# A change to a kernel

A Trainium2 kernel in Tile. Each change is traced through the code before it is run; then its result is given, and at the end why.

## The inputs

The reference program's inputs, by name, type and shape:

~~~text
x: float32 [32, 512, 64]
adj: float32 [512, 512]
L0_gnn_weight_self: float32 [64, 64]
L0_gnn_weight_neighbor: float32 [64, 64]
L0_gnn_bias: float32 [64]
L1_gnn_net_params: float32 [8192]
L2_gnn_W: float32 [64, 64]
L2_gnn_a: float32 [128]
L3_gnn_Wh: float32 [8, 64, 128]
L3_gnn_bh: float32 [8, 128]
L3_gnn_W_out: float32 [1024, 64]
L3_gnn_b_out: float32 [64]
~~~

## The kernel

This version passes the check below. Parts that the changes do not touch are left out, as marked.

~~~python
from contextlib import ExitStack
import concourse.bass as bass
import concourse.tile as tile
from concourse import mybir
from concourse.masks import make_identity
from concourse._compat import with_exitstack
F32 = mybir.dt.float32
AF = mybir.ActivationFunctionType
OP = mybir.AluOpType
AX = mybir.AxisListType
PSUM = bass.MemoryType.PSUM
P = 128
LN_EPS = 1e-5
GAT_NEG = -9000000000000000.0
FLOW_NEG = -1e16
BIG = 3.0e38
@with_exitstack
def fast_form(
    ctx: ExitStack,
    tc: tile.TileContext,
    x: bass.AP,
    adj: bass.AP,
# ... lines 23 to 34 left out
):
    nc = tc.nc
    B, N, F = x.shape
    C = N // P
    H, _, D = w_heads.shape
    G = min(8, B)
    NG = B // G
    F2 = 2 * F
    Q = P // 32
    const = ctx.enter_context(tc.tile_pool(name="const", bufs=1))
    xpool = ctx.enter_context(tc.tile_pool(name="xpool", bufs=1))
    tiny = ctx.enter_context(tc.tile_pool(name="tiny", bufs=4))
    ident = const.tile([P, P], F32, name="ident")
    make_identity(nc, ident)
    eps = const.tile([P, 1], F32, name="eps")
    nc.vector.memset(eps, LN_EPS)
    warm = tiny.tile([P, 1], F32, name="warm")
    nc.scalar.activation(warm, eps, AF.Sqrt)
    early = ctx.enter_context(tc.tile_pool(name="early", bufs=1))
    setup_ctx = ExitStack()
    setup = setup_ctx.enter_context(tc.tile_pool(name="setup", bufs=1))
    adj_p = setup.tile([P, C, C, P], F32, name="adj_p")
    adj_raw = setup.tile([P, C, N], F32, name="adj_raw", tag="raw")
    xs = [xpool.tile([P, G, C, F], F32, name=f"x{g}") for g in range(NG)]
    def load_x(g, k, step):
        nc.sync.dma_start(
            xs[g][:, k : k + step],
            x[g * G + k : g * G + k + step].rearrange("b (p c) f -> p b c f", c=C),
        )
# ... lines 64 to 66 left out
    def load_blockdiag(src, name):
        t = setup.tile([P, F2], F32, name=name)
        nc.vector.memset(t, 0.0)
        for k in range(2):
            nc.gpsimd.dma_start(t[k * F : (k + 1) * F, k * F : (k + 1) * F], src)
        return t
    ws2 = load_blockdiag(w_self, "ws2")
# ... lines 74 to 77 left out
    def load_row(src, name):
        t = setup.tile([P, F], F32, name=name)
        nc.gpsimd.dma_start(
            t, bass.AP(tensor=src.tensor, offset=src.offset, ap=[[0, P], [1, F]])
        )
        return t
    bias0_b = load_row(bias0, "bias0_b")
    a12 = const.tile([P, 2], F32, name="a12")
    b_out2 = const.tile([P, 1], F32, name="b_out2")
    wh_sb = const.tile([P, H, D], F32, name="wh_sb")
    for k in range(2):
        rows = slice(k * F, (k + 1) * F)
        nc.gpsimd.dma_start(a12[rows, :], a_gat.rearrange("(o f) -> f o", f=F))
        nc.gpsimd.dma_start(b_out2[rows, :], b_out.rearrange("(f o) -> f o", o=1))
        nc.sync.dma_start(wh_sb[rows], w_heads.rearrange("h f d -> f h d"))
    for k in range(4, G, 2):
# ... lines 94 to 96 left out
    wo_sb = const.tile([P, H, F], F32, name="wo_sb")
    nc.sync.dma_start(wo_sb, w_out.rearrange("(h d) f -> d h f", d=D))
    bh_raw = setup.tile([H, D], F32, name="bh_raw")
    nc.gpsimd.dma_start(bh_raw, b_heads)
    wgv = setup.tile([P, F + 1], F32, name="wgv")
    bh = const.tile([P, H], F32, name="bh")
    m2 = const.tile([P, H, F], F32, name="m2")
    bh01 = const.tile([P, H], F32, name="bh01")
    wa1 = setup.tile([P, P], F32, name="wa1")
    adj_t_ctx = ExitStack()
    adj_t_pool = adj_t_ctx.enter_context(tc.tile_pool(name="adjt", bufs=1))
    adj_t = adj_t_pool.tile([P, C, N], F32, name="adj_t")
    adj_f = adj_p.rearrange("p c k q -> p c (k q)")
    flow_neg = const.tile([P, C, N], F32, name="flow_neg")
    BC = B * C
    least = const.tile([P, BC + 1], F32, name="least")
    sound = const.tile([P, 2 + 2 * C], F32, name="sound")
    unsound = const.tile([1, 1], F32, name="unsound")
    least_out = const.tile([P, B // 2], F32, name="least_out")
    E_MAX = 5.0
    def masks():
        nc.vector.tensor_scalar(flow_neg, adj_f, 0.0, FLOW_NEG, op0=OP.is_equal, op1=OP.mult)
    root_d = const.tile([P, C], F32, name="root_d")
    urow = const.tile([P, N], F32, name="urow")
    def scales():
        own = tiny.tile([P, C], F32, name="own_edge")
# ... lines 123 to 130 left out
        root = tiny.tile([P, C], F32, name="root")
# ... lines 132 to 146 left out
    def judge_rows(c):
# ... lines 148 to 152 left out
        )
        nc.vector.tensor_tensor(t, t, adj_f[:, c], OP.subtract)
        nc.vector.scalar_tensor_tensor(t, t, -1.0, t, op0=OP.mult, op1=OP.max)
        nc.vector.scalar_tensor_tensor(
# ... lines 157 to 164 left out
    def halves(k):
        return slice(k * F, (k + 1) * F)
    def row_pair(name):
        return pairs_of[0].tile([P, 2, N], F32, name=name, tag="row")
    acc_of, pairs_of = [], []
    def acc(name, shape):
        return acc_of[0].tile(shape, F32, name=name, tag=acc_of[1])
    def judge():
        own = tiny.tile([P, 1], F32, name="own")
        nc.vector.tensor_reduce(own, sound, AX.X, OP.min)
        ps = acc("own_ps", [1, P])
        nc.tensor.transpose(ps, own, ident)
        nc.vector.tensor_reduce(unsound, ps, AX.X, OP.min)
        nc.vector.tensor_scalar(unsound, unsound, 0.0, None, op0=OP.is_equal)
    def order_adj():
        for c in range(C):
            (nc.vector.tensor_copy if c % 2 == 0 else nc.scalar.copy)(
                adj_p[:, c], adj_raw[:, c].rearrange("p (q k) -> p k q", k=C)
            )
    def transpose_adj(ps):
        for k in range(C):
            pt = ps.tile([P, N], F32, name="pt", tag="ps")
            for c in range(C):
                nc.tensor.transpose(pt[:, c * P : (c + 1) * P], adj_p[:, c, k, :], ident)
            nc.scalar.copy(adj_t[:, k, :], pt)
    def gat_weights():
# ... lines 191 to 196 left out
        wa = setup.tile([P, 2], F32, name="wa")
# ... lines 198 to 200 left out
        size = tiny.tile([P, 2], F32, name="size")
# ... lines 202 to 208 left out
    def flow_weights():
        whT = pairs_of[0].tile([P, H, 2, F], F32, name="whT", tag="row")
# ... lines 211 to 233 left out
    def pair_transpose(ps_pool, sb_tile, h, tag, evac, ps_tag="ps"):
        pt = ps_pool.tile([P, N], F32, name=f"{tag}_ps", tag=ps_tag)
        for c in range(C):
            nc.tensor.transpose(pt[:, c * P : (c + 1) * P], h[:, c], ident)
        t = sb_tile(tag)
        evac(t, pt)
        return t
    LATE = 7
    ROOM = 6
    tops = [const.tile([P, 32], F32, name=f"top{i}") for i in range(2)]
    for t in tops:
        nc.gpsimd.memset(t, 0.0)
    ones = const.tile([P, 32], F32, name="ones32")
    nc.gpsimd.memset(ones, 1.0)
    class Pair:
        def begin(self):
            self.p = {}
            self.top = tops[0]
            tops.append(tops.pop(0))
        def features(self, step):
            pass
        def make_hx(self):
            pass
        def make_g(self):
            pass
        def make_gs(self):
            pass
        def judge_product(self):
            pass
        def make_v(self):
            pass
        def y_pe(self):
            pass
        def y_act(self):
            pass
        def y_dve(self):
            pass
        def back(self):
            pass
        def back_dve(self):
            pass
        def back_pool(self):
            pass
        def store(self):
            pass
        def scores(self, r):
            g, x = self.terms()
            ps = ps_s.tile([P, 2, N], F32, name="s_ps", tag="s")
            self.s_ps[r] = ps
            for k in range(2):
                nc.tensor.matmul(
                    ps[:, k], lhsT=g[halves(k), r * P : (r + 1) * P], rhs=x[halves(k), :],
                    start=True, stop=True,
                )
        def maxima(self, r):
            if r == 0:
                self.begin()
            ps = self.s_ps.pop(r)
            self.p[r] = pbuf.tile([P, 2, N], F32, name="p_att")
            for k in range(2):
                at = k * C + r
                nc.vector.tensor_tensor_reduce(
                    out=self.p[r][:, k], in0=ps[:, k], in1=flow_neg[:, r], scale=-1.0,
                    scalar=BIG, op0=OP.add, op1=OP.min, accum_out=self.top[:, at : at + 1],
                )
        def spread_out(self):
            t = tiny.tile([P, 32], F32, name="top_t")
            nc.vector.transpose(t, self.top)
            self.top_row = dram.tile([2 * C, P], F32, name="top_row")
            for q in range(Q):
                nc.sync.dma_start(
                    self.top_row[:, q * 32 : (q + 1) * 32], t[q * 32 : q * 32 + 2 * C, :]
                )
        def spread_in(self):
            self.topb = wk.tile([P, 2, N], F32, name="topb")
            nc.sync.dma_start(
                self.topb.rearrange("p k n -> p (k n)"),
                self.top_row.rearrange("(o r) p -> o (r p)", o=1).to_broadcast([P, 2 * N]),
            )
        def shift(self, r):
            nc.gpsimd.tensor_tensor(self.p[r], self.p[r], self.topb, OP.subtract)
        def exps(self, r):
            to = self.p[r]
            if r % 2:
                to = self.joined = ps_s.tile([P, 2, N], F32, name="e_ps", tag="s")
            nc.scalar.activation(to, self.p[r], AF.Exp, scale=-1.0)
        def join(self, r):
            nc.vector.tensor_tensor(self.p[r], self.joined, self.p[r - 1], OP.add)
        def values(self, j):
            if j == 0:
                self.av = ps_v.tile([P, N], F32, name="av")
            for k in range(2):
                nc.tensor.matmul(
                    self.av[halves(k), :],
                    lhsT=self.v(k, j) if j % 2 else self.less_next(k, j),
                    rhs=self.p[j][:, k],
                    start=(j == 0), stop=(j == C - 1),
                )
        def totals(self):
            ps = ps_m.tile([P, N], F32, name="tot_ps", tag="m")
            for e in range(2):
                for k in range(2):
                    q = (2 * k + e) * 32
                    nc.tensor.matmul(
                        ps[q : q + 32, :], lhsT=ones, rhs=self.p[2 * e + 1][:, k],
                        start=True, stop=True,
                    )
            self.tot = wk.tile([P, N], F32, name="tot", bufs=1)
            self.parts = tiny.tile([P, 2, 8], F32, name="parts")
            nc.scalar.copy(self.tot, ps)
        def totals_out(self, e, queue):
            rows = self.tot.rearrange("(k e r) n -> k e r n", k=2, e=2)
            queue.dma_start(
                self.parts[:, e], rows[:, e, 0].rearrange("k (g i) -> k g i", i=8)
            )
        def recips(self):
            self.rec = tiny.tile([P, 8], F32, name="rec_flow")
            nc.vector.tensor_reduce(
                self.rec, self.parts.rearrange("p e i -> p i e"), AX.X, OP.add
            )
            nc.vector.reciprocal(self.rec, self.rec)
        def recips_out(self):
            self.rec_row = dram.tile([2, N], F32, name="rec_row")
            nc.sync.dma_start(
                self.rec_row.rearrange("k (g i) -> (k g) i", i=8), self.rec
            )
        def recips_in(self):
            self.recb = wk.tile([P, N], F32, name="recb")
            for k in range(2):
                nc.sync.dma_start(
                    self.recb[halves(k), :], self.rec_row[k : k + 1, :].to_broadcast([F, N])
                )
        def normalize(self):
            self.o = wk.tile([P, N], F32, name="o_att")
            nc.vector.tensor_tensor(self.o, self.av, self.recb, OP.mult)
    class Heads(Pair):
# ... lines 370 to 374 left out
        def __init__(self, b, i):
            self.b, self.i = b, i
            self.s_ps = {}
        def features(self, step):
            b = self.b
            if self.i:
                return
            mean, rstd = (t[:, b % 2] for t in flow_stats[b // 2])
            if step == 0:
                less = tiny.tile([P, C], F32, name="less")
                nc.scalar.mul(less, mean, -1.0)
                h = Heads.hn[b] = early.tile([P, C, F], F32, name="hn3", bufs=5)
                for c in range(C):
                    nc.scalar.activation(
                        h[:, c], xs[b // G][:, b % G, c], AF.Relu, bias=less[:, c : c + 1],
                        scale=1.0,
                    )
            elif step == 1:
                h = Heads.hn[b]
                for c in range(C):
                    nc.scalar.mul(h[:, c], h[:, c], rstd[:, c : c + 1])
            elif step == 2:
                h = Heads.hn[b]
                hs = Heads.hs[b] = early.tile([P, C, 2, F], F32, name="hs3", bufs=2)
                for c in range(C):
                    nc.scalar.mul(
                        hs[:, c], h[:, c, None].to_broadcast([P, 2, F]), root_d[:, c : c + 1]
                    )
                d = Heads.hd[b] = early.tile([P, C // 2, F], F32, name="hd3", bufs=5)
                nc.gpsimd.tensor_tensor(d, h[:, 0::2], h[:, 1::2], OP.subtract)
            else:
                nc.vector.tensor_reduce(
                    least[:, b * C : (b + 1) * C], Heads.hn[b], AX.X, OP.max
                )
        def make_hx(self):
            if self.i == 0:
                Heads.hx[self.b] = pair_transpose(
                    acc_of[0], lambda n: early.tile([P, N], F32, name=n, bufs=4),
                    Heads.hs.pop(self.b), "hx", nc.scalar.copy, acc_of[1],
                )
        def make_g(self):
# ... lines 416 to 432 left out
            for k in range(2):
                u = self.pair[k]
                u.g = early.tile([P, N], F32, name="g", bufs=3)
                nc.scalar.copy(u.g, pss[k])
        def y_pe(self):
            self.y = []
            for k in range(2):
                ps = ps_m.tile([P, N], F32, name="y_ps", tag="m")
                nc.tensor.matmul(
                    ps, lhsT=wh_sb[halves(k), 2 * self.i + k, :], rhs=self.o[halves(k), :],
                    start=True, stop=True,
                )
                self.y.append(ps)
        def y_act(self):
            self.cat = row_pair("cat")
            for k in range(2):
                h = 2 * self.i + k
                nc.scalar.activation(
                    self.cat[:, k], self.y[k], AF.Identity, bias=bh01[:, h : h + 1], scale=0.01
                )
                Heads.cat[self.b, h] = self.cat[:, k]
        def y_dve(self):
            for k in range(2):
                h = 2 * self.i + k
                nc.vector.scalar_tensor_tensor(
                    self.cat[:, k], self.y[k], bh[:, h : h + 1], self.cat[:, k],
                    op0=OP.add, op1=OP.max,
                )
        def terms(self):
            return self.g, self.x
        def v(self, k, j):
            return self.hnv[:, j, :]
        def less_next(self, k, j):
            return self.hdv[:, j // 2]
    class Out(Pair):
        def __init__(self, b):
            self.b = b
            self.s_ps = {}
        def product(self, h):
            if h == 0:
                self.gps = ps_g.tile([P, N], F32, name="gT_ps")
            for k in range(2):
                nc.tensor.matmul(
                    self.gps[halves(k), :], lhsT=wo_sb[:, h, :],
                    rhs=Heads.cat.pop((self.b + k, h)),
                    start=(h == 0), stop=(h == H - 1),
                )
        def keep_product(self):
            self.gT = wk.tile([P, N], F32, name="gT", bufs=LATE + 1)
            nc.scalar.copy(self.gT, self.gps)
        def make_v(self):
            ps = ps_m.tile([P, C, P], F32, name="gV_ps", tag="m")
            for c in range(C):
                nc.tensor.transpose(ps[:, c], self.gT[:, c * P : (c + 1) * P], ident)
            self.gV = wk.tile([P, C, P], F32, name="gV", bufs=1)
            nc.scalar.copy(self.gV, ps)
            self.gD = wk.tile([P, C // 2, P], F32, name="gD", bufs=1)
            nc.vector.tensor_tensor(
                self.gD, ps[:, 0::2], self.gV[:, 1::2], OP.subtract
            )
        def make_gs(self):
            self.gs = wk.tile([P, N], F32, name="gs")
            nc.gpsimd.tensor_tensor(self.gs, self.gT, urow, OP.mult)
        def judge_product(self):
            nc.vector.tensor_reduce(
                least_out[:, self.b // 2 : self.b // 2 + 1], self.gT, AX.X, OP.min,
                apply_absolute_value=True,
            )
        def terms(self):
            return self.gs, self.gs
        def v(self, k, j):
            return self.gV[:, j, halves(k)]
        def less_next(self, k, j):
            return self.gD[:, j // 2, halves(k)]
        def y_act(self):
            nc.scalar.activation(self.o, self.o, AF.Identity, bias=b_out2, scale=1.0)
        def back(self):
            self.ps = ps_m.tile([P, C, 2, F], F32, name="back_ps", tag="m")
            for c in range(C):
                nc.tensor.transpose(self.ps[:, c], self.o[:, c * P : (c + 1) * P], ident)
            y = row_pair("y")
            self.y, self.w = (
                y[:, k].rearrange("p (c k f) -> p c k f", k=2, c=C) for k in range(2)
            )
            nc.scalar.activation(self.w, self.ps, AF.Copy, bias=-1.0, scale=0.01)
        def back_dve(self):
            nc.vector.scalar_tensor_tensor(
                self.y, self.ps, -1.0, self.w, op0=OP.add, op1=OP.max
            )
        def back_pool(self):
            for k in range(2):
                nc.gpsimd.tensor_tensor(
                    self.y[:, :, k], self.y[:, :, k],
                    xs[self.b // G][:, self.b % G + k], OP.add,
                )
        def store(self):
            for k in range(2):
                nc.sync.dma_start(
                    out[self.b + k].rearrange("(p c) f -> p c f", c=C), self.y[:, :, k]
                )
    def any_zero():
        def across(src, rows, name):
            ps = ps_m.tile([P, P], F32, name=name, tag="m")
            n = src.shape[0]
            nc.tensor.transpose(ps[:rows, :n], src, ident[:n, :n])
            return ps[:rows, :n]
        own = tiny.tile([P, 1], F32, name="own")
        nc.vector.tensor_reduce(own, least, AX.X, OP.min)
        two = tiny.tile([1, 2], F32, name="two")
        nc.vector.tensor_reduce(two[:, 0:1], across(own, 1, "own_ps"), AX.X, OP.min)
        best = tiny.tile([B // 2, 2], F32, name="best")
        nc.vector.tensor_reduce(
            best,
            across(least_out, B // 2, "out_ps").rearrange("b (k f) -> b k f", k=2),
            AX.X, OP.max,
        )
        worst = tiny.tile([B // 2, 1], F32, name="worst")
        nc.vector.tensor_reduce(worst, best, AX.X, OP.min)
        nc.vector.tensor_reduce(
            two[:, 1:2], across(worst, 1, "worst_ps"), AX.X, OP.min
        )
        flag = tiny.tile([1, 1], F32, name="flag")
        nc.vector.tensor_reduce(flag, two, AX.X, OP.min)
        nc.vector.scalar_tensor_tensor(
            again, flag, 0.0, unsound, op0=OP.is_equal, op1=OP.max
        )
    def planned(units, products):
        class Nothing:
            def __getattr__(self, name):
                return lambda *args: None
        nothing = Nothing()
        def period(t):
            def unit(lag):
                return units[t - lag] if 0 <= t - lag < len(units) else nothing
            now, ahead = unit(0), unit(-1)
            for r in range(2, C):
                now.scores(r)
            unit(3).recips_in()
            unit(1).shift(0)
            unit(1).exps(0)
            unit(2).totals()
            unit(2).totals_out(1, nc.scalar)
            u, h = products.get(t - 1, (None, 0))
            if u and h == H - 1:
                u.keep_product()
            unit(1).shift(2)
            unit(1).exps(2)
            for r in range(2, C):
                now.maxima(r)
            now.spread_out()
            unit(2).totals_out(0, nc.sync)
            now.spread_in()
            for r in range(2):
                ahead.scores(r)
            unit(4).y_pe()
            unit(4).y_act()
            unit(3).normalize()
            for r in range(2):
                ahead.maxima(r)
            unit(4).back()
            unit(4).y_dve()
            unit(4).back_dve()
            unit(1).shift(1)
            unit(1).exps(1)
            for j in range(C):
                unit(2).values(j)
            u, h = products.get(t, (None, 0))
            if u:
                u.product(h)
            unit(2).recips()
            unit(2).recips_out()
            unit(1).join(1)
            unit(1).shift(3)
            unit(1).exps(3)
            unit(5).back_pool()
            unit(-2).make_gs()
            unit(5).store()
            unit(1).join(3)
            unit(-3).features(3)
            unit(-2).judge_product()
            unit(1).make_v()
            unit(-4).make_hx()
            unit(-2).make_g()
            for step in range(3):
                for lag, odd in ((step - 7, 0), (step - 11, 1)):
                    u = unit(lag)
                    if getattr(u, "i", None) == 0 and u.b % 2 == odd:
                        u.features(step)
            if t == len(units):
                any_zero()
        return period
    flow = []
    due = []
    products = {}
    late = []
    for b in range(0, B, 2):
        out_unit = Out(b)
        for i in range(H // 2):
            pair = [Heads(b + k, i) for k in range(2)]
            for k in range(2):
# ... lines 633 to 635 left out
                if k:
                    for e in range(2):
                        products[len(flow) + 3 + e] = out_unit, 2 * i + e
                if due and len(flow) >= due[0][0]:
                    v = due.pop(0)[1]
                    (flow if v.b < B - 2 - 2 * LATE else late).append(v)
        due.append((len(flow) + LATE, out_unit))
    flow += late + [due.pop()[1]]
    assert not due and len(late) == LATE
    flow_period = planned(flow, products)
    flow_stats = [None] * (B // 2)
    with (
        tc.tile_pool(name="pairs_a", bufs=H + 3) as pairs,
        tc.tile_pool(name="ln_a", bufs=3) as lnp,
        tc.tile_pool(name="h_a", bufs=6) as hap,
        tc.tile_pool(name="work_a", bufs=2) as work,
        tc.tile_pool(name="ps_a", bufs=4, space=PSUM) as ps_t,
        tc.tile_pool(name="ps_o", bufs=2, space=PSUM) as ps_o,
        tc.tile_pool(name="ps_g", bufs=2, space=PSUM) as ps_g,
    ):
        M = B // 2
        def pair_of(i):
            b = 2 * i
            return xs[b // G][:, b % G : b % G + 2]
        def centre(to, i):
            x4 = pair_of(i)
            mean = tiny.tile([P, 2, C], F32, name="mean", bufs=B // 2 + 12)
            nc.vector.tensor_reduce(mean, x4, AX.X, OP.add)
            nc.vector.tensor_scalar(mean, mean, 1.0 / F, None, op0=OP.mult)
            nc.vector.tensor_tensor(
                to, x4, mean[:, :, :, None].to_broadcast([P, 2, C, F]), OP.subtract
            )
            return mean
        class Norm:
            def __init__(self, i):
                self.i = i
            def a(self):
                self.h = hap.tile([P, C, 2, F], F32, name="hn")
                self.hv = self.h.rearrange("p c k f -> p k c f")
                centre(self.hv, self.i)
            def square(self):
                self.sq = lnp.tile([P, 2, C, F], F32, name="sq")
                nc.scalar.activation(self.sq, self.hv, AF.Square)
            def relu(self):
                for k in range(2):
                    nc.vector.scalar_tensor_tensor(
                        self.hv[:, k], self.hv[:, k], 0.0,
                        self.rstd[:, k, :, None].to_broadcast([P, C, F]),
                        op0=OP.max, op1=OP.mult,
                    )
        class Spread:
            def __init__(self):
                self.var = tiny.tile([P, 4, 2, C], F32, name="var")
                self.norms = []
            def add(self, n):
                nc.vector.tensor_reduce(self.var[:, len(self.norms)], n.sq, AX.X, OP.add)
                self.norms.append(n)
            def root(self):
                self.m = len(self.norms)
                if self.m:
                    self.std = tiny.tile([P, 4, 2, C], F32, name="std")
                    nc.scalar.activation(
                        self.std[:, : self.m], self.var[:, : self.m], AF.Sqrt,
                        bias=eps, scale=1.0 / F,
                    )
            def turn(self):
                if self.m:
                    rstd = tiny.tile([P, 4, 2, C], F32, name="rstd", bufs=B // 2 + 9)
                    nc.vector.reciprocal(rstd[:, : self.m], self.std[:, : self.m])
                    for j, n in enumerate(self.norms):
                        n.rstd = rstd[:, j]
        def neighbours(lhs):
            p = ps_t.tile([P, N], F32, name="nt_ps", tag="ps")
            for k in range(C):
                nc.tensor.matmul(
                    p, lhsT=lhs(k), rhs=adj_t[:, k, :], start=(k == 0), stop=(k == C - 1)
                )
            return p
        def copied(p, tag):
            t = work.tile([P, N], F32, name=tag, bufs=1 + (tag == "nt1b"))
            nc.scalar.copy(t, p)
            return t
        def flipped(h, tag):
            return pair_transpose(
                ps_t, lambda n: work.tile([P, N], F32, name=n, bufs=1), h, tag,
                nc.scalar.copy,
            )
        def project(terms, tag):
            p = ps_o.tile([P, C, 2, F], F32, name=tag, tag="po")
            for c in range(C):
                for i, (t, w) in enumerate(terms):
                    nc.tensor.matmul(
                        p[:, c],
                        lhsT=t[:, c * P : (c + 1) * P],
                        rhs=w,
                        start=(i == 0),
                        stop=(i == len(terms) - 1),
                    )
            return p
        class Gat:
            def __init__(self, i, h):
                self.i, self.h = i, h
            def flip(self):
                self.ht = flipped(self.h, "ht2")
            def prepare(self):
                self.wh_ps = [
                    ps_t.tile([P, C, F + 1], F32, name="wh_ps", tag="ps") for b in range(2)
# ... lines 743 to 750 left out
                e1 = ps_t.tile([P, N], F32, name="e1_ps", tag="ps")
# ... lines 752 to 756 left out
                self.v = work.tile([P, 2 * C, F + 1], F32, name="v")
                self.q = tiny.tile([P, 2 * C], F32, name="q")
# ... lines 759 to 765 left out
            def weigh(self):
                for b in range(2):
                    v = self.v[:, b * C : (b + 1) * C]
                    nc.vector.tensor_tensor(
                        v[:, :, :F], self.wh_ps[b][:, :, :F],
                        v[:, :, F:].to_broadcast([P, C, F]), OP.mult,
                    )
            def scores(self, part):
                self.s = getattr(self, "s", []) + [row_pair("s") for b in range(C // 2)]
                for b in range(part * C, (part + 1) * C):
                    nc.vector.scalar_tensor_tensor(
                        self.s[b // 2][:, b % 2], self.c, self.q[:, b : b + 1],
                        mask_t[b // C][:, b % C], op0=OP.max, op1=OP.mult,
                    )
            def values(self, rows=range(C)):
                if 0 in rows:
                    self.acc = [
                        ps_g.tile([P, C, F + 1], F32, name="acc") for k in range(2)
                    ]
                for r in rows:
                    for b in range(2 * C):
                        for k in range(2):
                            nc.tensor.matmul(
                                self.acc[k][:, r],
                                lhsT=self.s[b // 2][halves(k), b % 2, r * P : (r + 1) * P],
                                rhs=self.v[halves(k), b],
                                start=(b == 0), stop=(b == 2 * C - 1),
                            )
            def end(self):
                self.read()
                self.rest()
            def read(self):
                rec = tiny.tile([P, 2, C], F32, name="rec")
                self.sq = o = work.tile([P, 2, C, F], F32, name="o")
                for k in range(2):
                    nc.vector.reciprocal(rec[:, k], self.acc[k][:, :, F])
                    nc.vector.tensor_tensor(
                        o[:, k], self.acc[k][:, :, :F],
                        rec[:, k, :, None].to_broadcast([P, C, F]), OP.mult,
                    )
            def rest(self):
                o = self.sq
                e = row_pair("e")[:, 0].rearrange("p (k c f) -> p k c f", k=2, c=C)
                nc.scalar.activation(e, o, AF.Exp)
                x4 = pair_of(self.i)
                nc.vector.scalar_tensor_tensor(x4, o, 0.0, x4, op0=OP.max, op1=OP.add)
                nc.vector.scalar_tensor_tensor(x4, e, 1.0, x4, op0=OP.min, op1=OP.add)
                self.mean = centre(o, self.i)
                nc.scalar.activation(o, o, AF.Square)
                ended.append(self)
        n0, n1, n2, gat = {}, {}, {}, {}
        ended = []
        nt1b, z, po0 = {}, {}, {}
        def make(store, i):
            if 0 <= i < M:
                store[i] = Norm(i)
                return store[i]
        acc_of[:] = ps_t, "ps"
        pairs_of[:] = [pairs]
        def start():
            n = make(n0, 0)
            n.a()
            n.square()
            s = Spread()
            s.add(n)
            s.root()
            s.turn()
            n.relu()
            order_adj()
            transpose_adj(ps_t)
        def ends(i):
            po = project([(nt1b.pop(i), wl2[1])], "po1b")
            x4 = pair_of(i)
            for k in range(2):
                nc.vector.scalar_tensor_tensor(
                    x4[:, k], po[:, :, k, :], 0.0, x4[:, k], op0=OP.max, op1=OP.add
                )
        def middle(nt1):
            po = project([(nt1, wl2[0])], "po1a")
            z = work.tile([P, C, F2], F32, name="z", bufs=1)
            nc.scalar.activation(z, po.rearrange("p c b f -> p c (b f)"), AF.Relu)
            return z
        def slot(k, more):
            l0, l1 = 0 <= k < M, 0 <= k - 2 < M
            if l0:
                x2 = pair_of(k).rearrange("p k c f -> p (k c) f")
                nc.gpsimd.tensor_tensor(
                    x2, x2, bias0_b[:, None, :].to_broadcast([P, 2 * C, F]), OP.add
                )
# ... lines 855 to 923 left out
        def fill(n):
            p = ps_t.tile([P, N], F32, name="fill_ps", tag="ps")
            for i in range(n):
                nc.tensor.matmul(p, lhsT=ident, rhs=adj_t[:, 0, :], start=True, stop=True)
# ... lines 928 to 1003 left out
        mask_t = [
            setup.tile([P, C, N], F32, name=f"mask{b}", tag=("raw", "mask")[b])
            for b in range(2)
        ]
        def edges():
            for b in range(2):
                for k in range(2):
                    blocks = mask_t[b][:, k::2]
                    nc.vector.tensor_scalar(
                        blocks[halves(k)], adj_t[halves(k), b * C // 2 : (b + 1) * C // 2],
                        0.0, None, op0=OP.is_gt,
                    )
                    nc.sync.dma_start(blocks[halves(1 - k)], blocks[halves(k)])
# ... lines 1017 to 1039 left out
    pairs_of[:] = [ctx.enter_context(tc.tile_pool(name="pairs_b", bufs=H - 2))]
    pbuf = ctx.enter_context(tc.tile_pool(name="pbuf", bufs=4 * C - 2))
    wk = ctx.enter_context(tc.tile_pool(name="work_b", bufs=2))
    dram = ctx.enter_context(
        tc.tile_pool(name="dram", bufs=4, space=bass.MemoryType.DRAM)
    )
    ps_s = ctx.enter_context(tc.tile_pool(name="ps_s", bufs=2, space=PSUM))
    ps_m = ctx.enter_context(tc.tile_pool(name="ps_m", bufs=2, space=PSUM))
    ps_g = ctx.enter_context(tc.tile_pool(name="ps_g", bufs=1, space=PSUM))
    ps_v = ctx.enter_context(tc.tile_pool(name="ps_v", bufs=1, space=PSUM))
# ... lines 1050 to 1058 left out
    ):
        for k in range(-1, len(flow) + ROOM):
            flow_period(k)
@with_exitstack
# ... lines 1063 to 1078 left out
):
    nc = tc.nc
    B, N, F = x.shape
    C = N // P
    H, _, D = w_heads.shape
    G = min(8, B)
    NG = B // G
    F2 = 2 * F
    const = ctx.enter_context(tc.tile_pool(name="const", bufs=1))
    xpool = ctx.enter_context(tc.tile_pool(name="xpool", bufs=1))
    tiny = ctx.enter_context(tc.tile_pool(name="tiny", bufs=4))
    adj_p = const.tile([P, C, C, P], F32, name="adj_p")
    setup_ctx = ExitStack()
    setup = setup_ctx.enter_context(tc.tile_pool(name="setup", bufs=1))
    adj_raw = setup.tile([P, C, N], F32, name="adj_raw")
    nc.sync.dma_start(adj_raw, adj.rearrange("(p c) m -> p c m", c=C))
    xs = []
    for g in range(NG):
        xg = xpool.tile([P, G, C, F], F32, name=f"x{g}")
# ... lines 1098 to 1100 left out
    def load_blockdiag(src, name):
        t = const.tile([P, F2], F32, name=name)
        nc.vector.memset(t, 0.0)
        for k in range(2):
            nc.gpsimd.dma_start(t[k * F : (k + 1) * F, k * F : (k + 1) * F], src)
        return t
    ws2 = load_blockdiag(w_self, "ws2")
# ... lines 1108 to 1111 left out
    def load_row(src, name):
        t = const.tile([P, F], F32, name=name)
        nc.gpsimd.dma_start(
            t, bass.AP(tensor=src.tensor, offset=src.offset, ap=[[0, P], [1, F]])
        )
        return t
    bias0_b = load_row(bias0, "bias0_b")
    b_out_b = load_row(b_out, "b_out_b")
    a1 = const.tile([P, 2], F32, name="a1")
    nc.vector.memset(a1, 0.0)
    a2 = const.tile([P, 1], F32, name="a2")
    wh_sb = const.tile([P, H, D], F32, name="wh_sb")
    for k in range(2):
        rows = slice(k * F, (k + 1) * F)
        nc.gpsimd.dma_start(a1[rows, k : k + 1], a_gat[0:F].rearrange("(f o) -> f o", o=1))
        nc.gpsimd.dma_start(a2[rows, :], a_gat[F : 2 * F].rearrange("(f o) -> f o", o=1))
        nc.gpsimd.dma_start(wh_sb[rows], w_heads.rearrange("h f d -> f h d"))
    wo_sb = const.tile([P, H, F], F32, name="wo_sb")
    nc.gpsimd.dma_start(wo_sb, w_out.rearrange("(h d) f -> d h f", d=D))
    bh_raw = setup.tile([H, D], F32, name="bh_raw")
    nc.gpsimd.dma_start(bh_raw, b_heads)
    ident = const.tile([P, P], F32, name="ident")
    make_identity(nc, ident)
    eps = const.tile([P, 1], F32, name="eps")
    nc.vector.memset(eps, LN_EPS)
    a2b = const.tile([P, P], F32, name="a2b")
# ... lines 1138 to 1141 left out
    wgT2 = const.tile([P, F2], F32, name="wgT2")
    bh = const.tile([P, H], F32, name="bh")
    adj_t_ctx = ExitStack()
    adj_t_pool = adj_t_ctx.enter_context(tc.tile_pool(name="adjt", bufs=1))
    adj_t = adj_t_pool.tile([P, C, N], F32, name="adj_t")
    with tc.tile_pool(name="ps_setup", bufs=2, space=PSUM) as ps:
        for k in range(C):
            pt = ps.tile([P, N], F32, name="pt")
# ... lines 1150 to 1152 left out
        pw = ps.tile([P, N], F32, name="pt")
        nc.tensor.transpose(pw[:, :P], wg2, ident)
        nc.vector.tensor_copy(wgT2, pw[:, :P])
        pb = ps.tile([P, N], F32, name="pt")
        nc.tensor.transpose(pb[:, :H], bh_raw, ident[:H, :H])
        nc.vector.tensor_copy(bh, pb[:, :H])
    def stats(pool, g):
# ... lines 1160 to 1162 left out
        mean = tiny.tile([P, nb], F32, name="mean", bufs=NG + 1)
        nc.vector.tensor_reduce(mean, x3, AX.X, OP.add)
        nc.vector.tensor_scalar(mean, mean, 1.0 / F, None, op0=OP.mult)
        sq = pool.tile([P, nb, F], F32, name="sq")
        nc.vector.tensor_tensor(
            sq, x3, mean[:, :, None].to_broadcast([P, nb, F]), OP.subtract
        )
        nc.gpsimd.tensor_tensor(sq, sq, sq, OP.mult)
        var = tiny.tile([P, nb], F32, name="var")
        nc.vector.tensor_reduce(var, sq, AX.X, OP.add)
        std = tiny.tile([P, nb], F32, name="std")
        nc.scalar.activation(std, var, AF.Sqrt, bias=eps, scale=1.0 / F)
        rstd = tiny.tile([P, nb], F32, name="rstd", bufs=NG + 1)
        nc.vector.reciprocal(rstd, std)
        return mean, rstd
    def norm(pool, g, j, st):
        mean, rstd = st
        h = pool.tile([P, C, 2, F], F32, name="hn")
        for k in range(2):
            b = 2 * j + k
            cols = slice(b * C, (b + 1) * C)
            nc.vector.tensor_tensor(
                h[:, :, k, :], xs[g][:, b],
                mean[:, cols, None].to_broadcast([P, C, F]), OP.subtract,
            )
            nc.vector.scalar_tensor_tensor(
# ... lines 1189 to 1192 left out
    def pair_transpose(ps_pool, sb_pool, h, tag, evac):
        pt = ps_pool.tile([P, N], F32, name=f"{tag}_ps", tag="ps")
        for c in range(C):
            nc.tensor.transpose(pt[:, c * P : (c + 1) * P], h[:, c], ident)
        t = sb_pool.tile([P, N], F32, name=tag)
        evac(t, pt)
        return t
    gat_stats = []
    with (
        tc.tile_pool(name="ln_a", bufs=2) as lnp,
        tc.tile_pool(name="h_a", bufs=G // 2 + 2) as hap,
        tc.tile_pool(name="work_a", bufs=3) as wk,
        tc.tile_pool(name="ps_a", bufs=4, space=PSUM) as ps_t,
        tc.tile_pool(name="ps_o", bufs=4, space=PSUM) as ps_o,
    ):
        def neighbours(lhs, tag):
            p = ps_t.tile([P, N], F32, name=f"{tag}_ps", tag="ps")
            for k in range(C):
                nc.tensor.matmul(
                    p, lhsT=lhs(k), rhs=adj_t[:, k, :], start=(k == 0), stop=(k == C - 1)
                )
            t = wk.tile([P, N], F32, name=tag)
            nc.scalar.copy(t, p)
            return t
        def project(terms, tag):
            p = ps_o.tile([P, C, 2, F], F32, name=tag, tag="po")
            for c in range(C):
                for i, (t, w) in enumerate(terms):
                    nc.tensor.matmul(
                        p[:, c],
                        lhsT=t[:, c * P : (c + 1) * P],
                        rhs=w,
                        start=(i == 0),
                        stop=(i == len(terms) - 1),
                    )
            return p
        for g in range(NG):
            xg = xs[g]
            st = stats(lnp, g)
            hs = [norm(hap, g, j, st) for j in range(G // 2)]
            nc.gpsimd.tensor_tensor(
                xg.rearrange("p b c f -> p (b c) f"),
                xg.rearrange("p b c f -> p (b c) f"),
# ... lines 1236 to 1247 left out
            for j in range(G // 2):
                h = norm(hap, g, j, st)
                nt = neighbours(lambda k: h[:, k], "nt1")
                for i, w in enumerate(wl2):
                    po = project([(nt, w)], f"po1_{i}")
                    if i < len(wl2) - 1:
                        z = wk.tile([P, C, F2], F32, name="z")
# ... lines 1255 to 1264 left out
    soft = ctx.enter_context(tc.tile_pool(name="soft", bufs=2))
    wk = ctx.enter_context(tc.tile_pool(name="work_b", bufs=2))
    ps_s = ctx.enter_context(tc.tile_pool(name="ps_s", bufs=2, space=PSUM))
    ps_t = ctx.enter_context(tc.tile_pool(name="ps_t", bufs=2, space=PSUM))
    ps_v = ctx.enter_context(tc.tile_pool(name="ps_v", bufs=2, space=PSUM))
    ps_p = ctx.enter_context(tc.tile_pool(name="ps_p", bufs=2, space=PSUM))
    cap_ctx = ExitStack()
    cap_pool = cap_ctx.enter_context(tc.tile_pool(name="cap", bufs=1))
    cap = cap_pool.tile([P, C, N], F32, name="cap")
    adj_f = adj_p.rearrange("p c k q -> p c (k q)")
    nc.vector.tensor_scalar(cap, adj_f, 0.0, GAT_NEG, op0=OP.is_le, op1=OP.mult)
    for r in range(C):
        capb = soft.tile([P, N], F32, name="t_att")
        nc.vector.tensor_scalar(capb, adj_f[:, r], 0.0, BIG, op0=OP.is_gt, op1=OP.mult)
        nc.vector.tensor_tensor(cap[:, r], cap[:, r], capb, OP.add)
    class Unit:
        wide = False
        def begin(self):
            self.p = soft.tile([P, C, N], F32, name="p_att", bufs=3)
            self.sum = tiny.tile([P, C], F32, name="sum_att")
            self.negmax = tiny.tile([P, C], F32, name="negmax")
        def exp(self, r, logits, sign):
            nc.scalar.activation(
                self.p[:, r, :],
                logits,
                AF.Exp,
                bias=self.negmax[:, r : r + 1],
                scale=sign,
                accum_out=self.sum[:, r : r + 1],
            )
        def normalize(self):
            rec = tiny.tile([P, C], F32, name="rec")
            nc.vector.reciprocal(rec, self.sum)
            for r in range(C):
                nc.gpsimd.tensor_scalar(
                    self.p[:, r, :], self.p[:, r, :], rec[:, r : r + 1], 1.0,
                    op0=OP.mult, op1=OP.mult,
                )
        def transpose(self, j):
            if j == 0:
                self.pt = soft.tile([P, C, N], F32, name="pt_att")
            ps = ps_t.tile([P, N], F32, name="pt_ps")
            for r in range(C):
                nc.tensor.transpose(
                    ps[:, r * P : (r + 1) * P], self.p[:, r, j * P : (j + 1) * P], ident
                )
            nc.scalar.copy(self.pt[:, j, :], ps)
        def values(self, j):
            if self.wide:
                if j == 0:
                    self.av = ps_v.tile([P, N], F32, name="av", tag="av")
                nc.tensor.matmul(
                    self.av, lhsT=self.v(j), rhs=self.pt[:, j, :],
                    start=(j == 0), stop=(j == C - 1),
                )
            elif j == C - 1:
                self.av = ps_v.tile([P, C, F], F32, name="av_n", tag="av")
                for c in range(C):
                    for k in range(C):
                        nc.tensor.matmul(
                            self.av[:, c, :],
                            lhsT=self.pt[:, k, c * P : (c + 1) * P],
                            rhs=self.v(k),
                            start=(k == 0),
                            stop=(k == C - 1),
                        )
            if j == C - 1:
                self.end()
    def flow_rows(u, r, lhsT, rhs):
        ps = ps_s.tile([P, N], F32, name="s_ps")
        nc.tensor.matmul(ps, lhsT=lhsT, rhs=rhs, start=True, stop=True)
        s = soft.tile([P, N], F32, name="s_att")
        nc.vector.tensor_tensor(s, ps, adj_f[:, r, :], OP.mult)
        t = soft.tile([P, N], F32, name="t_att")
        nc.vector.tensor_scalar(t, s, 0.0, FLOW_NEG, op0=OP.is_equal, op1=OP.mult)
        ns = soft.tile([P, N], F32, name="ns_att")
# ... lines 1341 to 1345 left out
    class Gat(Unit):
        pair = {}
        def __init__(self, b):
            self.b = b
        def prep(self):
            b = self.b
            k = b % 2
            if k == 0:
                h = norm(wk, b // G, (b % G) // 2, gat_stats[b // G])
                ht = pair_transpose(ps_p, wk, h, "ht2", nc.vector.tensor_copy)
                pw = ps_p.tile([P, N], F32, name="wht_ps", tag="ps")
                nc.tensor.matmul(pw, lhsT=wgT2, rhs=ht, start=True, stop=True)
                wht = wk.tile([P, N], F32, name="wht")
                nc.vector.tensor_copy(wht, pw)
                pv = ps_p.tile([P, C, F2], F32, name="wh_ps", tag="ps")
# ... lines 1361 to 1365 left out
                wh = wk.tile([P, C, F2], F32, name="wh2")
                nc.scalar.copy(wh, pv)
                pe = ps_p.tile([P, C, 2], F32, name="e1_ps", tag="ps")
# ... lines 1369 to 1373 left out
                e1 = tiny.tile([P, C, 2], F32, name="e1")
# ... lines 1375 to 1379 left out
            pe2 = ps_p.tile([P, N], F32, name="e2_ps", tag="ps")
            nc.tensor.matmul(pe2, lhsT=a2b[rows, :], rhs=q["wht"][rows, :], start=True, stop=True)
            self.e2 = wk.tile([P, N], F32, name="e2")
            nc.scalar.copy(self.e2, pe2)
        def front(self, r):
            if r == 0:
                self.begin()
            e = soft.tile([P, N], F32, name="s_att")
            nc.vector.tensor_scalar(e, self.e2, self.e1[:, r, self.k : self.k + 1], None, op0=OP.add)
            l = soft.tile([P, N], F32, name="t_att")
            nc.vector.scalar_tensor_tensor(l, e, 0.2, e, op0=OP.mult, op1=OP.max)
            m = soft.tile([P, N], F32, name="ns_att")
            nc.vector.tensor_tensor(m, l, cap[:, r, :], OP.min)
            nc.vector.tensor_reduce(self.negmax[:, r : r + 1], m, AX.X, OP.max, negate=True)
            self.exp(r, m, 1.0)
        def v(self, j):
            return self.wh[:, j, self.k * F : (self.k + 1) * F]
        def end(self):
            av = self.av
            lo = wk.tile([P, C, F], F32, name="lo")
            nc.vector.tensor_scalar(lo, av, 0.0, None, op0=OP.min)
            nc.scalar.activation(lo, lo, AF.Exp)
            nc.vector.scalar_tensor_tensor(lo, lo, -1.0, av, op0=OP.add, op1=OP.max)
            xb = xs[self.b // G][:, self.b % G]
            nc.vector.tensor_tensor(xb, xb, lo, OP.add)
    class Head(Unit):
# ... lines 1406 to 1408 left out
        def __init__(self, b, h):
            self.b, self.h = b, h
        def prep(self):
# ... lines 1412 to 1423 left out
            pt = ps_p.tile([P, N], F32, name="hT_ps", tag="ps")
            nc.tensor.matmul(pt, lhsT=w, rhs=hx, start=True, stop=True)
            self.hT = wk.tile([P, N], F32, name="hT", bufs=3)
            nc.vector.tensor_copy(self.hT, pt)
            pv = ps_p.tile([P, C, D], F32, name="hV_ps", tag="ps")
# ... lines 1429 to 1432 left out
            self.hV = wk.tile([P, C, D], F32, name="hV", bufs=4)
            nc.scalar.copy(self.hV, pv)
        def front(self, r):
            if r == 0:
                self.begin()
            flow_rows(self, r, self.hT[:, r * P : (r + 1) * P], self.hT)
        def v(self, j):
            return self.hV[:, j, :]
        def end(self):
            o = wk.tile([P, N], F32, name="o_att")
            nc.scalar.activation(o, self.av, AF.Identity, bias=bh[:, self.h : self.h + 1])
            cat = wk.tile([P, N], F32, name="cat", bufs=H + 5)
            nc.vector.scalar_tensor_tensor(cat, o, 0.01, o, op0=OP.mult, op1=OP.max)
            Head.cat[self.b].append(cat)
    class Out(Unit):
        def __init__(self, b):
            self.b = b
        def prep(self):
            cat = Head.cat[self.b]
            pt = ps_p.tile([F, N], F32, name="g_ps", tag="ps")
# ... lines 1453 to 1456 left out
            self.gT = wk.tile([F, N], F32, name="gT")
            nc.vector.tensor_copy(self.gT, pt)
            pv = ps_p.tile([P, C, F], F32, name="gV_ps", tag="ps")
            for c in range(C):
                nc.tensor.transpose(pv[:, c], self.gT[:, c * P : (c + 1) * P], ident[:F, :F])
            self.gV = wk.tile([P, C, F], F32, name="gV")
            nc.scalar.copy(self.gV, pv)
        def front(self, r):
            if r == 0:
                self.begin()
            flow_rows(self, r, self.gT[:, r * P : (r + 1) * P], self.gT)
        def v(self, j):
            return self.gV[:, j, :]
        def end(self):
            o = wk.tile([P, C, F], F32, name="o_out")
            nc.vector.tensor_tensor(
                o, self.av, b_out_b[:, None, :].to_broadcast([P, C, F]), OP.add
            )
            nc.vector.scalar_tensor_tensor(o, o, 0.01, o, op0=OP.mult, op1=OP.max)
            xb = xs[self.b // G][:, self.b % G]
            nc.vector.tensor_tensor(xb, xb, o, OP.add)
            nc.sync.dma_start(out[self.b].rearrange("(p c) f -> p c f", c=C), xb)
    LAG = 3
    def run(units):
        units = units + [None] * 3
        units[0].prep()
        for k in range(len(units) * C):
            i, r = divmod(k, C)
            if units[i]:
                units[i].front(r)
                if r == C - 1:
                    units[i].normalize()
            for back, step in ((C + LAG, "transpose"), (C + LAG + 1, "values")):
                if k >= back:
                    u, j = divmod(k - back, C)
                    if units[u]:
                        getattr(units[u], step)(j)
            if r == 1 and i + 1 < len(units) and units[i + 1]:
                units[i + 1].prep()
    run([Gat(b) for b in range(B)])
    cap_ctx.close()
    with tc.tile_pool(name="ln_c", bufs=1) as lnp:
# ... lines 1499 to 1507 left out
def gnn_stack_kernel(tc: tile.TileContext, *args: bass.AP):
    nc = tc.nc
    with tc.tile_pool(name="flag", bufs=1) as pool:
        again = pool.tile([1, 1], mybir.dt.int32, name="again")
        fast_form(tc, *args, again)
        with tc.If(nc.values_load(again[0:1, 0:1])):
            general_form(tc, *args)
_INS = [
# ... lines 1516 to 1521 left out
def kernel(**inputs):
# ... lines 1523 to 1529 left out
    for name in _INS:
        a = _np.ascontiguousarray(inputs[name])
        arrays[f"in_{name}_dram"] = a
        args.append(
            nc.dram_tensor(
# ... lines 1535 to 1538 left out
    args.append(nc.dram_tensor("out_0_dram", shape, _mybir.dt.float32, kind="ExternalOutput").ap())
# ... lines 1540 to 1544 left out
~~~

## The check

Each version is built for the chip and then run in the instruction-level simulator with its race detector on. The run must end, and the outputs must be finite and agree with the reference within bounds. A version can fail by a data race, a semaphore race, a deadlock, NaN or inf, wrong values, a read of memory that it has not written, or a refusal by the build. The simulator fills memory that was never written with NaN and refuses most reads of bytes that still belong to an earlier tile. Tile gives a tile its slot at its first write; tiles of one tag take their slots in the order in which the code first writes them, while other ready work may be reordered; a deadlock over slots is found when the kernel is built.

## Change 1, to the kernel above

~~~diff
--- before.py
+++ after.py
@@ -264,6 +264,8 @@
             pass
         def y_pe(self):
             pass
+        def bias(self):
+            pass
         def y_act(self):
             pass
         def y_dve(self):
@@ -310,8 +312,8 @@
                 self.topb.rearrange("p k n -> p (k n)"),
                 self.top_row.rearrange("(o r) p -> o (r p)", o=1).to_broadcast([P, 2 * N]),
             )
-        def shift(self, r):
-            nc.gpsimd.tensor_tensor(self.p[r], self.p[r], self.topb, OP.subtract)
+        def shift(self, r, engine):
+            engine.tensor_tensor(self.p[r], self.p[r], self.topb, OP.subtract)
         def exps(self, r):
             to = self.p[r]
             if r % 2:
@@ -504,7 +506,7 @@
             return self.gV[:, j, halves(k)]
         def less_next(self, k, j):
             return self.gD[:, j // 2, halves(k)]
-        def y_act(self):
+        def bias(self):
             nc.scalar.activation(self.o, self.o, AF.Identity, bias=b_out2, scale=1.0)
         def back(self):
             self.ps = ps_m.tile([P, C, 2, F], F32, name="back_ps", tag="m")
@@ -568,15 +570,19 @@
             for r in range(2, C):
                 now.scores(r)
             unit(3).recips_in()
-            unit(1).shift(0)
-            unit(1).exps(0)
+            unit(6).store()
+            unit(4).bias()
+            if t != 1:
+                unit(1).shift(0, nc.gpsimd)
+                unit(1).exps(0)
             unit(2).totals()
             unit(2).totals_out(1, nc.scalar)
             u, h = products.get(t - 1, (None, 0))
             if u and h == H - 1:
                 u.keep_product()
-            unit(1).shift(2)
-            unit(1).exps(2)
+            if t != 1:
+                unit(1).shift(2, nc.gpsimd)
+                unit(1).exps(2)
             for r in range(2, C):
                 now.maxima(r)
             now.spread_out()
@@ -589,11 +595,17 @@
             unit(3).normalize()
             for r in range(2):
                 ahead.maxima(r)
+            if t == 1:
+                for r in (0, 2, 1, 3):
+                    unit(1).shift(r, nc.vector)
+                    if r < 3:
+                        unit(1).exps(r)
             unit(4).back()
             unit(4).y_dve()
             unit(4).back_dve()
-            unit(1).shift(1)
-            unit(1).exps(1)
+            if t != 1:
+                unit(1).shift(1, nc.gpsimd)
+                unit(1).exps(1)
             for j in range(C):
                 unit(2).values(j)
             u, h = products.get(t, (None, 0))
@@ -602,11 +614,11 @@
             unit(2).recips()
             unit(2).recips_out()
             unit(1).join(1)
-            unit(1).shift(3)
+            if t != 1:
+                unit(1).shift(3, nc.gpsimd)
             unit(1).exps(3)
             unit(5).back_pool()
             unit(-2).make_gs()
-            unit(5).store()
             unit(1).join(3)
             unit(-3).features(3)
             unit(-2).judge_product()
@@ -618,7 +630,7 @@
                     u = unit(lag)
                     if getattr(u, "i", None) == 0 and u.b % 2 == odd:
                         u.features(step)
-            if t == len(units):
+            if t == len(units) + 1:
                 any_zero()
         return period
     flow = []
~~~

### Trace

1. Diff in order.
 - `Pair` gains a no-op `bias`.
 - `shift(self, r, engine)` takes the engine. It touches `p_att` tiles and `topb`.
 - `Out.y_act` is renamed `bias`. It works in place on `o_att` (work_b, 2 slots).
 - `period` head: `unit(6).store()` and `unit(4).bias()` are added, and shift/exps of r=0 and r=2 are guarded by `t != 1`.
 - After `ahead.maxima`, a branch for `t == 1` does all four shifts on `nc.vector` and exps 0, 2, 1. This touches pbuf, `topb` and the ps_s tag "s".
 - shift/exps of r=1 and shift of r=3 are guarded; `exps(3)` stays common.
 - `unit(5).store()` is removed. It touched `y` of tag "row".
 - `any_zero()` moves from t = len to t = len + 1. It touches the ps_m tag "m", `least`, `least_out` and `again`.

2. Names and signatures. Every printed call in `period` passes `(r, engine)`. For missing units, `Nothing.__getattr__` returns `lambda *args: None`, which takes two arguments. `unit(4).bias()` on a Heads unit reaches the no-op in `Pair`. `Out` now lacks its own `y_act` and inherits `Pair.y_act`, so the bias is added exactly once. `b_out2` is a [P, 1] const tile loaded at setup. The names resolve.

3. Bias timing. Is `self.o` already written when `unit(4).bias()` runs at the head of the period? For unit u, `normalize` runs in period u+3, writing `self.o` from `self.av` and `self.recb`. `bias` comes in period u+4, so the tile was written one period earlier. `back` then transposes `self.o` in u+4, after bias in code order, and Tile makes the dependency on the same tile.
 Slots: `o_att` has two. In period u+4 `normalize` of unit u+1 takes the other slot. Unit u+2's `o_att` comes in period u+5, after every reader of u's tile (`bias`, `back` in u+4) in code order. No cycle comes out of this. Moving `bias` to the head of the period only makes it earlier.

4. Store at lag 6. Which bytes are stored, and do they stay? `back` in u+4 allocates `y = row_pair("y")`, and `back_dve` writes `self.y`. `back_pool` in u+5 adds `xs`, and `store` at the head of u+6 reads `self.y[:, :, k]`. No other method rewrites `self.y` of an Out unit. The sync queue's store waits on the GpSimd add from u+5, whose order Tile takes from the tile access.

5. Does the longer life deadlock the "row" tag? There are `H - 2` slots. Each period's lag-4 unit makes at most one such tile: `cat` in `y_act` or `y` in `back`. The y tile is first written in u+4. The next allocation is in u+5 at `y_act` or `back`; in the old code the store came later in u+5, so y was still held there. The one after is in u+6 at `y_act` or `back`, and the new store stands ahead of both in the code. So the tiles held at each allocation, in code order, are the same as before the change.
 The cats: lines 633 to 635 are left out; if they append the unit first, the k=1 unit at index n has products in n+4 and n+5. Then the cats of n-1 and n are released in n+5 after the n+1 allocation. That timing is not touched. The store depends on `back_pool` in u+5, which needs only `y` and `xs`. It waits on nothing allocated later, and the possibility of a slot deadlock falls away.

6. Sync queue order. Head of period t: `recips_in` for unit t-3, then the store of unit t-6. The store waits on the GpSimd add from period t-1. That add sits behind `shift(3)` for unit t-2, which needs its `topb`, loaded by `spread_in` in period t-2. That `spread_in` is issued before the store on the same queue. `spread_in` of period t stands behind the store but is not needed by it. The waits run backwards in time only.

7. The tail. `range(-1, len(flow) + ROOM)` with ROOM=6 ends at len+5. `unit(6)` at len+5 is index len-1, the last Out unit (`due.pop()[1]`). Its `back_pool` is at len+4. Every Out unit is stored, with none falling off the end.

8. Period t=1 by hand. `unit(1)` is unit 0, a Heads unit.
 - Head: `now.scores(2)` and `(3)` of unit 1 take the two "s" slots. No shift follows.
 - `now.maxima(2)`, `(3)` read them. `spread_out` and `spread_in` of unit 1 write the second `topb`; unit 0's `topb` from period 0 remains in the first.
 - `ahead.scores(0)`, `(1)` and `ahead.maxima(0)`, `(1)` for unit 2 take and finish two more "s" tiles.
 - New branch: shift 0, exps 0 (in place on `p[0]`); shift 2, exps 2; shift 1, exps 1 into an `e_ps`; shift 3.
 - `join(1)` reads `joined` from exps 1 and exp'd `p[0]`. `exps(3)` then makes a new `e_ps`, and `join(3)` reads it with exp'd `p[2]`.
 Could `joined` be overwritten before `join(1)`? `if r < 3` leaves exps 3 out of the branch, so there is one assignment before each join. Each r is shifted once and exponentiated once.

9. Slots in t=1. "s" order is s2, s3, s0', s1', e1, e3. e1 needs s0' released by `ahead.maxima(0)`, ahead of it in code; e3 needs s1' released likewise. `topb` of unit 0 has its last read in t=1, and unit 2's `topb` is first written in t=2. pbuf has 14 slots: units 0 and 1 hold 4 each and unit 2 holds 2, making 10. No exhaustion.

10. Is t=0 or t=2 short of a shift? At t=0 `unit(1)` is nothing. At t=2 the guards are true, with order 0, 2, 1, 3 on GpSimd for unit 1. Unit 1's `p` was last written by `maxima` on VectorE in earlier code. The tiles of unit 0 shifted by VectorE are read by ScalarE, and Tile sets those waits.

11. Operand legality of `nc.vector.tensor_tensor(p, p, topb, subtract)`: all are float32 SBUF, shape [P, 2, N], start partition 0. By the Trainium skill's "VectorE: DVE Perf Modes", two SBUF inputs that start in different quadrants are the hang condition; here both start in quadrant 0. float32 `tensor_tensor` has only the 1x mode, so the in-place form reads each element before its own write. The arithmetic is the same fp32 subtraction.

12. `any_zero` at t = len+1. The loop reaches len+5, so it runs once. `least` and `least_out` are complete: `features(3)` has lag -3 and `judge_product` lag -2, both over before len. The "m" tiles of that period (totals of the last unit, any `back_ps` or `y_ps`) have their readers earlier in the period. Each `across` tile is read at once by a reduce, so two slots suffice. `again` is written well before `values_load`, which follows the whole of `fast_form`. Space: no new tile or larger `bufs` appears anywhere.

13. Weighing. No fault was followed to a failure. The riskiest new access is the lag-6 read of `y` by `store`, whose tag has few slots; it is closed by its place ahead of `unit(4).y_act()` and `unit(4).back()` in the period. Next is the t=1 branch, closed by `if r < 3` together with the common `exps(3)`. Left-out lines of `make_g`, `stats` and others do not bear on the printed calls. The forecast is a pass.

Verdict before the run: it passes the check (chance of passing: 93 in 100).

### Result

The version passed the check. It also gave the right result on a Trainium2 chip.

## Why change 1 passed

A near version produced NaN or inf:

~~~text
NonfiniteError: rec_flow_4178 has 134 nonfinite elements, 13.0859375%
~~~

From that version to this one:

~~~diff
--- before.py
+++ after.py
@@ -599,5 +599,6 @@
                 for r in (0, 2, 1, 3):
                     unit(1).shift(r, nc.vector)
-                    unit(1).exps(r)
+                    if r < 3:
+                        unit(1).exps(r)
             unit(4).back()
             unit(4).y_dve()
@@ -616,5 +617,5 @@
             if t != 1:
                 unit(1).shift(3, nc.gpsimd)
-                unit(1).exps(3)
+            unit(1).exps(3)
             unit(5).back_pool()
             unit(-2).make_gs()
~~~

The fragile spot is the single attribute `self.joined` in `exps`. `exps(1)` and `exps(3)` each bind it to a new `e_ps` tile, and `join(r)` reads whichever was bound last. At t == 1 the new branch runs ahead of `unit(1).join(1)`. `if r < 3` keeps `exps(3)` out of it, and the common `unit(1).exps(3)` stands after `join(1)`, so each join reads its own block.

The near version ran `exps(3)` inside the branch. Both joins then read block 3's exponentials and block 1's were never read. `totals` sums `self.p[2 * e + 1]`, so unit 0's sum was e0 + e3 + e2 + e3, without e1. Likely, where nearly all the weight of a node lay in block 1, the other exponentials underflowed to zero, the sum was zero and `nc.vector.reciprocal(self.rec, self.rec)` gave inf. The message fits: `rec_flow` is [P, 8], 1024 elements, and 134 of them are 13.0859375%. It does not say inf or NaN, nor name the unit. The deciding rule, that a later binding of a Python attribute replaces the earlier one, comes from the code.

The trace in hindsight. The forecast was right. Step 8 decided it: it asked whether `joined` could be overwritten before `join(1)` and closed that with `if r < 3`, the very line whose absence broke the near version. Recounted: 4 * C - 2 = 14 pbuf slots against 10 held, e1 following s0' and e3 following s1' in two "s" slots, and the last store at len + 5. Step 5's cat timing rests on the left-out lines around `products`, as it says itself. Step 13 ranked the lag-6 store above the t == 1 branch, though the near failure lay in the branch. The passing run settles the slot doubts of steps 3, 5 and 9 for the build.

To carry over. When calls that hand over a tile through one object attribute are moved or regrouped for a special period, list each binding and each read in code order for that period, and check that every read follows its own binding with no other between.
